# A change to a kernel

A Trainium2 kernel in raw Bass for eight cores. Each change is traced through the code before it is run; then its result is given, and at the end why.

## The inputs

The reference program's inputs, by name, type and shape, before any split over the cores:

~~~text
x: float32 [2, 2048, 512]
ctx_768: float32 [2, 77, 384]
L0_xattn_norm_g: float32 [512]
L0_xattn_norm_b: float32 [512]
L0_xattn_tnorm_g: float32 [384]
L0_xattn_tnorm_b: float32 [384]
L0_xattn_Wq: float32 [512, 512]
L0_xattn_bq: float32 [512]
L0_xattn_Wk: float32 [384, 512]
L0_xattn_bk: float32 [512]
L0_xattn_Wv: float32 [384, 512]
L0_xattn_bv: float32 [512]
L0_ffn_U1: float32 [512, 128]
L0_ffn_V1: float32 [128, 2048]
L0_ffn_b1: float32 [2048]
L0_ffn_U2: float32 [2048, 128]
L0_ffn_V2: float32 [128, 512]
L0_ffn_b2: float32 [512]
~~~

## The kernel

This version passes the check below. Parts that the changes do not touch are left out, as marked.

~~~python
from contextlib import ExitStack
import numpy as np
import concourse.bass as bass
from concourse import mybir
ALU = mybir.AluOpType
ACT = mybir.ActivationFunctionType
AX = mybir.AxisListType
F32 = mybir.dt.float32
F32R = mybir.dt.float32r
P = 128
CORES = 8
EPS = 1e-5
HEADS = 16
DMA = 16
VECS = (("ng", 4), ("nb", 4), ("tg", 3), ("tb", 3), ("bq", 4), ("bk", 4), ("b1", 16))
def xattn_ffn(nc, x, ctx, vecs, rows, Wq, Wk, Wv, U1, V1, U2, V2, out):
    TB, D = x.shape
    N, L = ctx.shape
    F = V1.shape[1]
    RANK = V2.shape[0]
    HD = D // HEADS
    DC, LC, FC, TT = D // P, L // P, F // P, TB // P
    J = P // HD
    G = HEADS // J
    TH = TB // 2
    FP = FC // 2
    SCALE = float(HD) ** -0.5
    RING = 3
    HOLD = 3
    assert TB == 512 and D == 512 and RANK == P and J == 4 and DC == G
    with ExitStack() as stack:
        def sb(name, shape, dt=F32):
            return stack.enter_context(nc.sbuf_tensor(name, shape, dt))
        def sem(name):
            return stack.enter_context(nc.semaphore(name))
        xs = sb("xs", [P, TT, D])
        xn = sb("xn", [P, TT, D])
        x1 = sb("x1", [P, TT, D])
        xt = sb("xt", [P, DC, TB])
        wq = sb("wq", [P, G, DC * P])
        xth = sb("xth", [P, DC, TH], F32R)
        xtl = sb("xtl", [P, DC, TH], F32R)
        wqs = sb("wqs", [P, 2, G, DC * P], F32R)
        wk = sb("wk", [P, LC, D])
        wv = sb("wv", [P, LC, D])
        u1 = sb("u1", [P, DC, RANK])
        u1_chunks = sb("u1_chunks", [P, RANK])
        v1 = sb("v1", [P, F])
        u2 = sb("u2", [P, FC, RANK])
        v2 = sb("v2", [P, D])
        qh = sb("qh", [P, G, TB], F32R)
# ... lines 52 to 60 left out
        ones = sb("ones", [N, G, HD])
        w = sb("w", [N, 2, HEADS, TH])
        yt = sb("yt", [P, 2, G, TH])
        mid = sb("mid", [P, 2, TB], F32R)
        mid2 = sb("mid2", [P, 2, TB], F32R)
        v2s = sb("v2s", [P, 2, D], F32R)
        v1s = sb("v1s", [P, 2, F], F32R)
        row_v = sb("row_v", [N, D])
        row_o = sb("row_o", [P, D])
        vec = sb("vec", [P, sum(n for _, n in VECS)])
        ident = sb("ident", [P, P])
        select_raw = sb("select_raw", [P, G])
        mhalf = sb("mhalf", [P, 2])
        inv_d = sb("inv_d", [P, 1])
        bks = sb("bks", [P, G])
        table = sb("table", [P, 1])
        mneg = sb("mneg", [P, TT, P])
        mneg_t = sb("mneg_t", [P, TB], F32R)
        select = sb("select", [P, G, N], F32R)
        rinv = sb("rinv", [P, TT, HEADS])
        cst = sb("cst", [N, 6]); cmv = sb("cmv", [N, 2]); cvar = sb("cvar", [N, 1]); crs = sb("crs", [N, 1])
        st1 = sb("st1", [P, TT, 6]); mv1 = sb("mv1", [P, TT, 2]); var1 = sb("var1", [P, TT]); rs1 = sb("rs1", [P, TT])
        st2 = sb("st2", [P, TT, 6]); mv2 = sb("mv2", [P, TT, 2]); var2 = sb("var2", [P, TT]); rs2 = sb("rs2", [P, TT])
        y = xn
        u2s = wqs[:].rearrange("p s g (f r) -> p s (g f) r", r=RANK)
        hs = (qh, ql)
        x1b = xn
        x1t = xt
        sums = wk[:, 0, :].rearrange("p (a t) -> p a t", a=2)
        p_sb, mid_f = wk[:, 1, :], wk[:, 2, :]
        h = wv[:, 0:2, :]
        xo = xs
        col, at = {}, 0
        for name, n in VECS:
            col[name] = vec[:, at:at + n]
            at += n
        quad = stack.enter_context(nc.psum_tensor("quad", [P, J, 512], F32))
        high = [stack.enter_context(nc.psum_tensor(f"bank{i}", [P, 512], F32))[:] for i in range(J, 8)]
        bank = [quad[:, i, :] for i in range(J)] + high
        ctx_bank, key_bank, val_bank, mean_bank = bank[5], bank[4], bank[6], bank[5]
        turn_bank = [bank[0:2], bank[4:6]]
        q_bank = [[bank[6], bank[7], bank[6], bank[7]], [bank[7], bank[6], bank[7], bank[6]]]
        max_bank = [bank[0:4], [bank[4], bank[5], bank[4], bank[5]]]
        turned_max = [bank[0], bank[7]]
        y_bank = [[bank[4], bank[5]], [bank[5], bank[0]]]
        sum_bank = [bank[6], bank[6]]
        yb_bank = [[bank[7], bank[4]], [bank[3], bank[0]]]
        back_bank = [[bank[1], bank[2]], [bank[5], bank[3]]]
        p_bank = [bank[7], bank[0]]
        rsb_bank = [bank[1], bank[5]]
        h_bank = [bank[4], bank[7], bank[1]]
        u2_bank = [bank[2], bank[6]]
        out_bank = [bank[3], bank[0], bank[5], bank[2]]
        ctx_in = sem("ctx_in"); vec_in = sem("vec_in"); rowv_in = sem("rowv_in"); rowo_in = sem("rowo_in")
        x_in = [sem(f"x_in{t}") for t in range(TT)]
        wq_in = [sem(f"wq_in{g}") for g in range(G)]
        wk_in = [sem(f"wk_in{c}") for c in range(LC)]
        wv_in = sem("wv_in"); u1_in = sem("u1_in"); v1_in = sem("v1_in"); u2_in = sem("u2_in"); v2_in = sem("v2_in")
        out_done = sem("out_done")
        consts = sem("consts"); ident_done = sem("ident_done"); zeroed = sem("zeroed"); ones_done = sem("ones_done")
        select_sum = sem("select_sum"); select_done = sem("select_done")
        ctx_step = sem("ctx_step"); ctx_rstd = sem("ctx_rstd"); ctx_norm = sem("ctx_norm")
        ct_full = sem("ct_full"); ct_done = sem("ct_done")
        st1_done = sem("st1_done"); mv1_done = sem("mv1_done"); ln1_var = sem("ln1_var"); ln1_rstd = sem("ln1_rstd")
        norm_done = sem("norm_done"); xt_full = sem("xt_full"); xt_act = sem("xt_act"); xt_dve = sem("xt_dve")
        xth_done = sem("xth_done"); xtl_done = sem("xtl_done"); wq_hi = sem("wq_hi"); wq_lo = sem("wq_lo")
        k_full = sem("k_full"); bks_done = sem("bks_done"); kf_done = sem("kf_done")
        kh_done = sem("kh_done"); kbd_dve = sem("kbd_dve"); kbd_act = sem("kbd_act"); kl_done = sem("kl_done")
        v_full = sem("v_full"); v_done = sem("v_done")
        u1_sum = sem("u1_sum"); mean_full = sem("mean_full"); u1_done = sem("u1_done")
        q_full = sem("q_full"); q_hi = sem("q_hi"); q_lo = sem("q_lo")
        max_full = sem("max_full"); max_done = sem("max_done"); mt_full = sem("mt_full"); mt_done = sem("mt_done")
        sc_full = sem("sc_full"); exp_done = sem("exp_done")
        y_full = sem("y_full"); sum_full = sem("sum_full"); yt_done = sem("yt_done"); sums_done = sem("sums_done")
        sb_full = sem("sb_full"); yb_full = sem("yb_full"); rinv_done = sem("rinv_done"); div_done = sem("div_done")
        x1_done = sem("x1_done"); st2_done = sem("st2_done"); mv2_done = sem("mv2_done")
        ln2_var = sem("ln2_var"); ln2_rstd = sem("ln2_rstd"); rsb_full = sem("rsb_full")
        back_full = sem("back_full"); x1t_done = sem("x1t_done")
        p_full = sem("p_full"); p_copy = sem("p_copy"); mid_f_done = sem("mid_f_done"); mid_hi = sem("mid_hi")
        mid_done = sem("mid_done")
        v1_hi = sem("v1_hi"); v1_lo = sem("v1_lo"); u2_hi = sem("u2_hi"); u2_lo = sem("u2_lo")
        h_full = sem("h_full"); gelu_done = sem("gelu_done"); h_hi_act = sem("h_hi_act"); h_hi_dve = sem("h_hi_dve")
        h_lo = sem("h_lo"); h_used = sem("h_used")
        mid2_hi = sem("mid2_hi"); mid2_done = sem("mid2_done"); v2_hi = sem("v2_hi"); v2_lo = sem("v2_lo"); x1b_done = sem("x1b_done"); out_full = sem("out_full"); out_sum = sem("out_sum")
        def half_cols(half):
            return slice(TH * half, TH * (half + 1))
        def tile_cols(t):
            return slice(P * t, P * (t + 1))
        block = stack.enter_context(nc.Block())
        @block.sync
        def _(sp):
            sp.dma_start(c_raw[:], ctx).then_inc(ctx_in, DMA)
            for t in range(2):
                sp.dma_start(xs[:, t, :], x[P * t:P * (t + 1), :]).then_inc(x_in[t], DMA)
            sp.dma_start(vec[:], vecs).then_inc(vec_in, DMA)
            for c in range(LC):
                sp.dma_start(wk[:, c, :], Wk[:, c, :]).then_inc(wk_in[c], DMA)
            for g in range(G):
                sp.dma_start(wq[:, g, :], Wq[g]).then_inc(wq_in[g], DMA)
            for t in range(2, TT):
                sp.dma_start(xs[:, t, :], x[P * t:P * (t + 1), :]).then_inc(x_in[t], DMA)
            sp.dma_start(wv[:], Wv).then_inc(wv_in, DMA)
            sp.dma_start(row_v[:], rows[:, 0:D].to_broadcast([N, D])).then_inc(rowv_in, DMA)
            sp.dma_start(u1[:], U1).then_inc(u1_in, DMA)
            sp.dma_start(v1[:], V1).then_inc(v1_in, DMA)
            sp.dma_start(u2[:], U2).then_inc(u2_in, DMA)
# ... lines 167 to 173 left out
        def _(pe):
            def warm_up(n):
                pe.wait_ge(ident_done, 1)
                for _ in range(n):
                    pe.matmul(bank[7][:, 0:P], ident[:], ident[:], start=True, stop=True)
            def turn_context():
                pe.wait_ge(ctx_norm, 1)
                for c in range(LC):
                    mm = pe.transpose(ctx_bank[:, N * c:N * (c + 1)], c_nrm[:, P * c:P * (c + 1)], ident[0:N, 0:N])
                mm.then_inc(ct_full, 1)
            def turn(t):
                half, i = divmod(t, 2)
                pe.wait_ge(norm_done, t + 1)
                if t == 2:
                    pe.wait_ge(ct_done, LC)
                    pe.wait_ge(kf_done, 1)
                for c in range(DC):
                    o = turn_bank[half][c // 2]
                    at = TH * (c % 2) + P * i
                    mm = pe.transpose(o[:, at:at + P], xn[:, t, P * c:P * (c + 1)], ident[:])
                    if c % 2 == 1:
                        mm.then_inc(xt_full, 1)
            def keys(c):
                pe.wait_ge(wk_in[c], DMA)
                pe.wait_ge(ct_done, c + 1)
                for g in range(G):
                    mm = pe.matmul(key_bank[:, N * g:N * (g + 1)], wk[:, c, P * g:P * (g + 1)], c_t[:, c, :],
                                   start=(c == 0 and g == 0), stop=(c == LC - 1 and g == G - 1))
                if c == LC - 1:
                    mm.then_inc(k_full, 1)
            def values(c):
                if c == 0:
                    pe.wait_ge(wv_in, DMA)
                    pe.wait_ge(q_lo, G - 1)
                mm = pe.matmul(val_bank[0:N, :], c_t[:, c, :], wv[:, c, :], start=(c == 0), stop=(c == LC - 1))
                if c == LC - 1:
                    mm.then_inc(v_full, 1)
            def mean_u1():
                pe.wait_ge(u1_sum, 1)
                pe.wait_ge(xth_done, DC)
                pe.wait_ge(xt_dve, 4)
                pe.matmul(mean_bank[:, 0:RANK], inv_d[:].to_broadcast([P, P]), u1_chunks[:], start=True,
                          stop=True).then_inc(mean_full, 1)
            def project_q(half, g):
# ... lines 218 to 225 left out
                if half == 0:
                    for i, c in enumerate((0, 2, 1, 3)):
                        if g == 0:
                            pe.wait_ge(xt_dve if c >= 2 else xt_act, i // 2 + 1)
                        mm = pe.matmul(o[:, 0:TH], wq[:, g, P * c:P * (c + 1)], xt[:, c, 0:TH],
                                       start=(i == 0), stop=(i == DC - 1))
                else:
                    pe.wait_ge(wq_hi, g + 1)
                    for c in range(DC):
                        if g == 0:
                            pe.wait_ge(xth_done, c + 1)
                        pe.matmul(o[:, 0:TH], wqs[:, 0, g, P * c:P * (c + 1)], xth[:, c, :], start=(c == 0), stop=False)
                    pe.wait_ge(wq_lo, g + 1)
                    for c in range(DC):
                        pe.matmul(o[:, 0:TH], wqs[:, 1, g, P * c:P * (c + 1)], xth[:, c, :], start=False, stop=False)
                    if g == 0:
                        pe.wait_ge(xtl_done, 1)
                    for c in range(DC):
                        mm = pe.matmul(o[:, 0:TH], wqs[:, 0, g, P * c:P * (c + 1)], xtl[:, c, :], start=False,
                                       stop=(c == DC - 1))
                mm.then_inc(q_full, 1)
            def max_pass(half, g, k):
                t, s = 2 * half + k, 2 * g + k
# ... lines 249 to 252 left out
                if half == 1 and s == 0:
                    pe.wait_ge(u1_done, 1)
                deep = 4 if half == 0 else 2
                if s >= deep:
                    pe.wait_ge(max_done, 2 * G * half + s + 1 - deep)
                pe.matmul(max_bank[half][s % 4][:, 0:J * N], qh[:, g, tile_cols(t)], kbd[:, g, :],
                          start=True, stop=True).then_inc(max_full, 1)
            def turn_max(half):
                pe.wait_ge(max_done, 2 * G * (half + 1))
                if half == 1:
                    pe.wait_ge(q_lo, 2 * G)
                for k in range(2):
                    mm = pe.transpose(turned_max[half][:, P * k:P * (k + 1)], mneg[:, 2 * half + k, :], ident[:])
                mm.then_inc(mt_full, 1)
            def scores(half, pair):
# ... lines 268 to 272 left out
                if half == 0 and pair == 0:
                    pe.wait_ge(select_done, 1)
                    pe.wait_ge(kl_done, 1)
                tokens = half_cols(half)
                for i in range(2):
                    g = 2 * pair + i
                    at = slice(TH * i, TH * (i + 1))
                    for j in range(J):
                        r = slice(HD * j, HD * (j + 1))
                        pe.matmul(quad[0:N, j, at], kbd[r, g, N * j:N * (j + 1)], qh[r, g, tokens], start=True, stop=False)
                    for j in range(J):
                        r = slice(HD * j, HD * (j + 1))
                        pe.matmul(quad[0:N, j, at], kl[r, g, :], qh[r, g, tokens], start=False, stop=False)
                    for j in range(J):
                        r = slice(HD * j, HD * (j + 1))
                        pe.matmul(quad[0:N, j, at], kbd[r, g, N * j:N * (j + 1)], ql[r, g, tokens], start=False, stop=False)
                    for j in range(J):
                        r = slice(HD * j, HD * (j + 1))
                        mm = pe.matmul(quad[0:N, j, at], select[r, g, :], mneg_t[r, tokens], start=False, stop=True)
                mm.then_inc(sc_full, 1)
            def weights_values(half, g):
# ... lines 294 to 310 left out
                    mm = pe.matmul(sum_bank[half][HD * j:HD * (j + 1), 0:TH], ones[:, g, :], w[:, half, hd, :],
                                   start=(g == 0), stop=(g == G - 1))
                if g == G - 1:
                    mm.then_inc(sum_full, 1)
            def turn_y(half):
                pe.wait_ge(sums_done, half + 1)
                for k in range(2):
                    mm = pe.transpose(sum_bank[half][:, P * k:P * (k + 1)], sums[:, half, P * k:P * (k + 1)], ident[:])
                mm.then_inc(sb_full, 1)
                pe.wait_ge(yt_done, 2 * half + 2)
                if half == 0:
                    pe.wait_ge(mt_done, 2)
                for k in range(2):
                    for g in range(G):
                        mm = pe.transpose(yb_bank[half][k][:, P * g:P * (g + 1)], yt[:, half, g, P * k:P * (k + 1)],
                                          ident[:])
                    mm.then_inc(yb_full, 1)
            def turn_back(t):
                half, k = divmod(t, 2)
                if half == 0:
                    pe.wait_ge(exp_done, 2 * G)
                pe.wait_ge(x1_done, t + 1)
                for c in range(DC):
                    mm = pe.transpose(back_bank[half][k][:, P * c:P * (c + 1)], x1[:, t, P * c:P * (c + 1)], ident[:])
                mm.then_inc(back_full, 1)
            def down1(half):
                pe.wait_ge(x1t_done, 2 * half + 2)
                if half == 0:
                    pe.wait_ge(u1_done, 1)
                for c in range(DC):
                    mm = pe.matmul(p_bank[half][:, 0:TH], u1[:, c, :], x1t[:, c, half_cols(half)],
                                   start=(c == 0), stop=(c == DC - 1))
                mm.then_inc(p_full, 1)
            def spread_rstd(half):
                pe.wait_ge(ln2_rstd, half + 1)
                for k in range(2):
                    t = 2 * half + k
                    mm = pe.matmul(rsb_bank[half][:, P * k:P * (k + 1)], rs2[:, t:t + 1].to_broadcast([P, P]), ident[:],
                                   start=True, stop=True)
                mm.then_inc(rsb_full, 1)
            def hidden(half, pair):
                n = FP * half + pair
                if pair == 0:
                    pe.wait_ge(mid_hi, half + 1)
                if n == 0:
                    pe.wait_ge(v1_lo, 4)
                if n >= RING:
                    pe.wait_ge(gelu_done, 2 * (n + 1 - RING))
                for i in range(2):
                    cols = slice(P * (2 * pair + i), P * (2 * pair + i + 1))
                    o = h_bank[n % RING][:, TH * i:TH * (i + 1)]
                    pe.matmul(o, v1s[:, 0, cols], mid[:, 0, half_cols(half)], start=True, stop=False)
                    pe.matmul(o, v1s[:, 1, cols], mid[:, 0, half_cols(half)], start=False, stop=False)
                    if pair == 0:
                        pe.wait_ge(mid_done, half + 1)
                    mm = pe.matmul(o, v1s[:, 0, cols], mid[:, 1, half_cols(half)], start=False, stop=True)
                mm.then_inc(h_full, 1)
            def down2_hi(half, pair):
# ... lines 369 to 376 left out
                for i in range(2):
                    f = 2 * pair + i
                    for part in range(2):
                        pe.matmul(o, u2s[:, part, f, :], hs[0][:, n % HOLD, TH * i:TH * (i + 1)],
                                  start=(f == 0 and part == 0), stop=False)
            def down2_lo(half, pair):
                n = FP * half + pair
                o = u2_bank[half][:, 0:TH]
                pe.wait_ge(h_lo, n + 1)
                for i in range(2):
                    f = 2 * pair + i
                    mm = pe.matmul(o, u2s[:, 0, f, :], hs[1][:, n % HOLD, TH * i:TH * (i + 1)],
                                   start=False, stop=(f == FC - 1))
                mm.then_inc(h_used, 1)
            def up2(t):
                pe.wait_ge(mid2_hi, t + 1)
                if t == 0:
                    pe.wait_ge(v2_lo, 1)
                    pe.wait_ge(mid_done, 2)
                pe.matmul(out_bank[t][:], mid2[:, 0, tile_cols(t)], v2s[:, 0, :], start=True, stop=False)
                pe.matmul(out_bank[t][:], mid2[:, 0, tile_cols(t)], v2s[:, 1, :], start=False, stop=False)
                pe.wait_ge(mid2_done, t + 1)
                pe.matmul(out_bank[t][:], mid2[:, 1, tile_cols(t)], v2s[:, 0, :], start=False, stop=True).then_inc(out_full, 1)
            warm_up(10)
            warm_up(1)
# ... lines 402 to 521 left out
        def _(act):
            def exp_table():
                act.wait_ge(consts, 1)
                act.activation(table[:], mhalf[:, 0:1], ACT.Exp)
            def gelu_table():
                act.activation(table[:], mhalf[:, 0:1], ACT.Gelu_apprx_tanh)
            def context():
                act.wait_ge(vec_in, DMA)
                act.wait_ge(ct_full, 1)
                for c in range(LC):
                    act.activation(c_t[:, c, :], ctx_bank[:, N * c:N * (c + 1)], ACT.Identity, bias=col["tb"][:, c:c + 1],
                                   scale=col["tg"][:, c:c + 1]).then_inc(ct_done, 1)
            def key_block(j):
                act.wait_ge(kh_done, 1)
                act.wait_ge(zeroed, 1)
                act.activation(kbd[HD * j:HD * (j + 1), :, N * j:N * (j + 1)], kh[HD * j:HD * (j + 1), :, :],
                               ACT.Copy).then_inc(kbd_act, 1)
            def turned():
                act.wait_ge(xt_full, 3)
                for c in range(2):
                    act.activation(xt[:, c, half_cols(0)], turn_bank[0][0][:, TH * c:TH * (c + 1)], ACT.Identity,
                                   bias=col["nb"][:, c:c + 1], scale=col["ng"][:, c:c + 1]).then_inc(xt_act, 1)
            def turned_hi(c):
                if c < 2:
                    act.wait_ge(xt_full, 7)
                else:
                    act.wait_ge(xt_dve, 4)
                act.activation(xth[:, c, :], turn_bank[1][c // 2][:, TH * (c % 2):TH * (c % 2 + 1)], ACT.Identity,
                               bias=col["nb"][:, c:c + 1], scale=col["ng"][:, c:c + 1]).then_inc(xth_done, 1)
            def query_weight_hi(g):
                act.wait_ge(wq_in[g], DMA)
                act.activation(wqs[:, 0, g, :], wq[:, g, :], ACT.Copy).then_inc(wq_hi, 1)
            def query(half, g):
                act.wait_ge(q_full, G * half + g + 1)
                act.activation(qh[:, g, half_cols(half)], q_bank[half][g][:, 0:TH], ACT.Identity,
                               bias=col["bq"][:, g:g + 1]).then_inc(q_hi, 1)
            def exponent(half, g):
                act.wait_ge(sc_full, 2 * half + g // 2 + 1)
                act.activation(w[:, half, J * g:J * (g + 1), :], quad[0:N, :, TH * (g % 2):TH * (g % 2 + 1)],
                               ACT.Exp).then_inc(exp_done, 1)
            def lift(half, i):
                act.wait_ge(y_full, 2 * half + i + 1)
                act.activation(yt[:, half, 2 * i:2 * i + 2, :], y_bank[half][i][:].rearrange("p (g t) -> p g t", g=2),
                               ACT.Copy).then_inc(yt_done, 1)
            def turned_back(t):
                half, k = divmod(t, 2)
                act.wait_ge(back_full, t + 1)
                act.activation(x1t[:, :, tile_cols(t)], back_bank[half][k][:].rearrange("p (c t) -> p c t", c=DC),
                               ACT.Copy).then_inc(x1t_done, 1)
            def copy_p(half):
                act.wait_ge(p_full, half + 1)
                act.activation(p_sb[:, half_cols(half)], p_bank[half][:, 0:TH], ACT.Copy).then_inc(p_copy, 1)
            def weight_hi(part):
                cols = slice(D * part, D * (part + 1))
                act.wait_ge(v1_in, DMA)
                act.activation(v1s[:, 0, cols], v1[:, cols], ACT.Copy).then_inc(v1_hi, 1)
            def weight3_hi():
                act.wait_ge(v2_in, DMA)
                act.activation(v2s[:, 0, :], v2[:], ACT.Copy).then_inc(v2_hi, 1)
            def weight2_hi(part):
                four = slice(4 * part, 4 * (part + 1))
                act.wait_ge(u2_in, DMA)
                act.wait_ge(q_full, G + part + 1)
                act.activation(u2s[:, 0, four, :], u2[:, four, :], ACT.Copy).then_inc(u2_hi, 1)
            def gelu(half, pair):
                n = FP * half + pair
                act.wait_ge(h_full, n + 1)
                if n >= 2:
                    act.wait_ge(h_lo, n - 1)
                for i in range(2):
                    f = 2 * pair + i
                    act.activation(h[:, n % 2, TH * i:TH * (i + 1)], h_bank[n % RING][:, TH * i:TH * (i + 1)],
                                   ACT.Gelu_apprx_tanh, bias=col["b1"][:, f:f + 1]).then_inc(gelu_done, 1)
            def round_h(pair):
                act.wait_ge(gelu_done, 2 * pair + 2)
                if pair >= HOLD:
                    act.wait_ge(h_used, pair + 1 - HOLD)
                act.activation(hs[0][:, pair % HOLD, :], h[:, pair % 2, :], ACT.Copy).then_inc(h_hi_act, 1)
            exp_table()
            context()
# ... lines 602 to 614 left out
            turned_hi(3)
            query(0, 3)
            query(1, 0)
            query(1, 1)
            weight2_hi(0)
            weight2_hi(1)
            query(1, 2)
            weight_hi(0)
            exponent(0, 0)
            exponent(0, 1)
            query(1, 3)
            weight2_hi(2)
            weight_hi(1)
            exponent(0, 2)
            exponent(0, 3)
            lift(0, 0)
            weight3_hi()
            weight_hi(2)
            exponent(1, 0)
            exponent(1, 1)
            weight2_hi(3)
            lift(0, 1)
            exponent(1, 2)
            exponent(1, 3)
            lift(1, 0)
            weight_hi(3)
            turned_back(0)
            turned_back(1)
            lift(1, 1)
            copy_p(0)
            gelu_table()
            gelu(0, 0)
            round_h(0)
            gelu(0, 1)
            turned_back(2)
            round_h(1)
            gelu(0, 2)
            round_h(2)
            gelu(0, 3)
            round_h(3)
            gelu(0, 4)
            round_h(4)
            turned_back(3)
            gelu(0, 5)
            gelu(0, 6)
            round_h(5)
            copy_p(1)
            round_h(6)
            gelu(0, 7)
            round_h(7)
            gelu(1, 0)
            gelu(1, 1)
            gelu(1, 2)
# ... lines 668 to 673 left out
        def _(dve):
            def select_sums():
                dve.wait_ge(ident_done, 1)
                dve.tensor_reduce(select_raw[:], ident[:].rearrange("p (j i) -> p i j", j=J)[:, 0:G, :], AX.X,
                                  ALU.add).then_inc(select_sum, 1)
            def context_stats():
                dve.wait_ge(ctx_in, DMA)
                dve.bn_stats(cst[:], c_raw[:]).then_inc(ctx_step, 1)
            def context_variance():
                dve.wait_ge(ctx_step, 1)
                dve.bn_aggr(cmv[:], cst[:]).then_inc(ctx_step, 1)
            def context_eps():
                dve.wait_ge(ctx_step, 2)
                dve.tensor_scalar(cvar[:], cmv[:, 1:2], EPS, None, ALU.add).then_inc(ctx_step, 1)
            def context_normalise():
                dve.wait_ge(ctx_rstd, 1)
                dve.tensor_scalar(c_nrm[:], c_raw[:], cmv[:, 0:1], crs[:], ALU.subtract, ALU.mult).then_inc(ctx_norm, 1)
            def key_bias():
                dve.wait_ge(vec_in, DMA)
                dve.tensor_scalar(bks[:], col["bk"], SCALE, None, ALU.mult).then_inc(bks_done, 1)
            def keys_out():
                dve.wait_ge(k_full, 1)
                dve.wait_ge(bks_done, 1)
                dve.scalar_tensor_tensor(out=kf[:], in0=key_bank[:, 0:G * N].rearrange("p (g n) -> p g n", g=G), scalar=SCALE,
                                         in1=bks[:].unsqueeze(2).to_broadcast([P, G, N]), op0=ALU.mult,
                                         op1=ALU.add).then_inc(kf_done, 1)
            def keys_hi():
                dve.wait_ge(kf_done, 1)
                dve.tensor_copy(kh[:], kf[:]).then_inc(kh_done, 1)
            def key_block(j):
                dve.wait_ge(kh_done, 1)
                dve.wait_ge(zeroed, 1)
                dve.tensor_copy(kbd[HD * j:HD * (j + 1), :, N * j:N * (j + 1)],
                                kh[HD * j:HD * (j + 1), :, :]).then_inc(kbd_dve, 1)
            def u1_sums():
                dve.wait_ge(u1_in, DMA)
                dve.tensor_reduce(u1_chunks[:], u1[:].rearrange("p c n -> p n c"), AX.X, ALU.add).then_inc(u1_sum, 1)
            def u1_centred():
                dve.wait_ge(mean_full, 1)
                dve.tensor_tensor(u1[:], u1[:], mean_bank[:, 0:RANK].unsqueeze(1).to_broadcast([P, DC, RANK]),
                                  ALU.subtract).then_inc(u1_done, 1)
            def values_out():
                dve.wait_ge(v_full, 1)
                dve.wait_ge(rowv_in, DMA)
                dve.tensor_tensor(vs[:], val_bank[0:N, :], row_v[:], ALU.add).then_inc(v_done, 1)
            def stats1(t):
                dve.wait_ge(x_in[t], DMA)
                dve.bn_stats(st1[:, t, :], xs[:, t, :]).then_inc(st1_done, 1)
            def aggregate1(t):
                dve.wait_ge(st1_done, t + 1)
                dve.bn_aggr(mv1[:, t, :], st1[:, t, :]).then_inc(mv1_done, 1)
            def variance1(t):
                dve.wait_ge(mv1_done, t + 1)
                dve.tensor_scalar(var1[:, t:t + 1], mv1[:, t, 1:2], 1.0 + EPS, EPS * EPS, ALU.mult, ALU.add).then_inc(ln1_var, 1)
            def normalise(t):
                dve.wait_ge(ln1_rstd, t + 1)
                dve.tensor_scalar(xn[:, t, :], xs[:, t, :], mv1[:, t, 0:1], rs1[:, t:t + 1], ALU.subtract,
                                  ALU.mult).then_inc(norm_done, 1)
            def turned(half):
                dve.wait_ge(xt_full, 4 * half + 4)
                for c in range(2, DC):
                    dve.tensor_scalar(xt[:, c, half_cols(half)], turn_bank[half][1][:, TH * (c - 2):TH * (c - 1)],
                                      col["ng"][:, c:c + 1], col["nb"][:, c:c + 1], ALU.mult, ALU.add).then_inc(xt_dve, 1)
            def turned_low(c):
                dve.wait_ge(xth_done, 2)
                dve.tensor_scalar(xt[:, c, TH:TB], turn_bank[1][0][:, TH * c:TH * (c + 1)],
                                  col["ng"][:, c:c + 1], col["nb"][:, c:c + 1], ALU.mult, ALU.add).then_inc(xt_dve, 1)
            def tokens_lo():
                dve.wait_ge(xth_done, DC)
                dve.wait_ge(xt_dve, 6)
                dve.tensor_tensor(xtl[:], xt[:, :, TH:TB], xth[:], ALU.subtract).then_inc(xtl_done, 1)
            def query_lo(half, g):
                n = G * half + g
                dve.wait_ge(q_hi, n + 1)
                dve.scalar_tensor_tensor(out=ql[:, g, half_cols(half)], in0=q_bank[half][g][:, 0:TH],
                                         scalar=col["bq"][:, g:g + 1], in1=qh[:, g, half_cols(half)], op0=ALU.add,
                                         op1=ALU.subtract).then_inc(q_lo, 1)
            def reduce_max(half, g, k):
                t, s = 2 * half + k, 2 * g + k
                if s == 0 and half == 0:
                    dve.wait_ge(zeroed, 2)
                dve.wait_ge(max_full, 2 * G * half + s + 1)
                dve.tensor_reduce(mneg[:, t, g:g + HD * (J - 1) + 1:HD],
                                  max_bank[half][s % 4][:, 0:J * N].rearrange("p (j n) -> p j n", j=J), AX.X, ALU.max,
                                  negate=True).then_inc(max_done, 1)
            def turned_max_copy(half):
                dve.wait_ge(mt_full, half + 1)
                dve.tensor_copy(mneg_t[:, half_cols(half)], turned_max[half][:, 0:TH]).then_inc(mt_done, 1)
            def sums_copy(half):
                dve.wait_ge(sum_full, half + 1)
                dve.tensor_copy(sums[:, half, :], sum_bank[half][:, 0:TH]).then_inc(sums_done, 1)
            def invert(half):
                dve.wait_ge(sb_full, half + 1)
                for k in range(2):
                    dve.reciprocal(rinv[:, 2 * half + k, :].rearrange("p (g j) -> p g j", j=J),
                                   sum_bank[half][:, P * k:P * (k + 1)].rearrange("p (j i) -> p i j", j=J)[:, 0:G, :]).then_inc(rinv_done, 1)
            def divide(t):
                half, k = divmod(t, 2)
                dve.wait_ge(rinv_done, t + 1)
                dve.wait_ge(yb_full, t + 1)
                dve.tensor_tensor(y[:, t, :].rearrange("p (h d) -> p h d", d=HD),
                                  yb_bank[half][k][:].rearrange("p (h d) -> p h d", d=HD),
                                  rinv[:, t, :].unsqueeze(2).to_broadcast([P, HEADS, HD]), ALU.mult).then_inc(div_done, 1)
            def residual(t):
                dve.wait_ge(div_done, t + 1)
                dve.tensor_tensor(x1[:, t, :], xs[:, t, :], y[:, t, :], ALU.add).then_inc(x1_done, 1)
            def stats2(t):
                dve.wait_ge(x1_done, t + 1)
                dve.bn_stats(st2[:, t, :], x1[:, t, :]).then_inc(st2_done, 1)
            def aggregate2(t):
                dve.wait_ge(st2_done, t + 1)
                dve.bn_aggr(mv2[:, t, :], st2[:, t, :]).then_inc(mv2_done, 1)
            def variance2(half):
                two = slice(2 * half, 2 * half + 2)
                dve.wait_ge(mv2_done, 2 * half + 2)
                dve.tensor_scalar(var2[:, two], mv2[:, two, 1], EPS, None, ALU.add).then_inc(ln2_var, 1)
            def middle(half):
                cols = half_cols(half)
                dve.wait_ge(p_copy, half + 1)
                dve.wait_ge(rsb_full, half + 1)
                dve.tensor_tensor(mid_f[:, cols], rsb_bank[half][:, 0:TH], p_sb[:, cols], ALU.mult).then_inc(mid_f_done, 1)
            def middle_hi(half):
                cols = half_cols(half)
                dve.wait_ge(mid_f_done, half + 1)
                dve.tensor_copy(mid[:, 0, cols], mid_f[:, cols]).then_inc(mid_hi, 1)
            def middle_lo(half):
                cols = half_cols(half)
                dve.wait_ge(mid_hi, half + 1)
                dve.tensor_tensor(mid[:, 1, cols], mid_f[:, cols], mid[:, 0, cols], ALU.subtract).then_inc(mid_done, 1)
            def split_hi(pair):
                n = FP + pair
                dve.wait_ge(gelu_done, 2 * n + 2)
                dve.wait_ge(h_used, n + 1 - HOLD)
                dve.tensor_copy(hs[0][:, n % HOLD, :], h[:, n % 2, :]).then_inc(h_hi_dve, 1)
            def split(half, pair):
                n = FP * half + pair
                dve.wait_ge(h_hi_dve if half else h_hi_act, pair + 1)
                dve.tensor_tensor(hs[1][:, n % HOLD, :], h[:, n % 2, :], hs[0][:, n % HOLD, :],
                                  ALU.subtract).then_inc(h_lo, 1)
            def middle2(t):
                half = t // 2
                dve.wait_ge(h_used, FP * (half + 1))
                at = P * (t % 2)
                dve.tensor_copy(mid2[:, 0, tile_cols(t)], u2_bank[half][:, at:at + P]).then_inc(mid2_hi, 1)
            def middle2_lo(t):
                at = P * (t % 2)
                dve.wait_ge(mid2_hi, t + 1)
                dve.tensor_tensor(mid2[:, 1, tile_cols(t)], u2_bank[t // 2][:, at:at + P], mid2[:, 0, tile_cols(t)],
                                  ALU.subtract).then_inc(mid2_done, 1)
            def result(t):
                dve.wait_ge(x1b_done, t + 1)
                dve.wait_ge(out_full, t + 1)
                dve.tensor_tensor(xo[:, t, :], out_bank[t][:], x1b[:, t, :], ALU.add).then_inc(out_sum, 1)
# ... lines 827 to 872 left out
            query_lo(1, 0)
            reduce_max(1, 0, 0)
            turned_max_copy(0)
            reduce_max(1, 0, 1)
            query_lo(1, 1)
            reduce_max(1, 1, 0)
            query_lo(1, 2)
            reduce_max(1, 1, 1)
            reduce_max(1, 2, 0)
            reduce_max(1, 2, 1)
            query_lo(1, 3)
            reduce_max(1, 3, 0)
            reduce_max(1, 3, 1)
            turned_max_copy(1)
            sums_copy(0)
            invert(0)
            divide(0)
            divide(1)
            residual(0)
            residual(1)
            stats2(0)
            stats2(1)
            aggregate2(0)
            sums_copy(1)
            aggregate2(1)
            variance2(0)
            middle(0)
            middle_hi(0)
            invert(1)
            middle_lo(0)
            divide(2)
            residual(2)
            divide(3)
            residual(3)
            split(0, 0)
            stats2(2)
            aggregate2(2)
            split(0, 1)
            stats2(3)
            aggregate2(3)
            variance2(1)
            split(0, 2)
            split(0, 3)
            split(0, 4)
            split(0, 5)
            middle(1)
            middle_hi(1)
            middle_lo(1)
            split(0, 6)
            split(0, 7)
            split_hi(0)
            split(1, 0)
            split_hi(1)
            split(1, 1)
            middle2(0)
            split_hi(2)
            middle2(1)
            split(1, 2)
            split_hi(3)
            split(1, 3)
            split_hi(4)
            split(1, 4)
            middle2_lo(0)
            split_hi(5)
            split(1, 5)
            split_hi(6)
            split(1, 6)
            split_hi(7)
            middle2_lo(1)
            split(1, 7)
            result(0)
            middle2(2)
# ... lines 945 to 951 left out
        def _(pool):
            def constants():
                pool.memset(mhalf[:], -0.5).then_inc(consts, 1)
                pool.memset(ident[:], 0.0).then_inc(consts, 1)
                pool.memset(inv_d[:], 1.0 / D)
            def identity():
                pool.wait_ge(consts, 2)
                pool.affine_select(out=ident[:], in_=ident[:], compare_op=ALU.not_equal, fill=1.0, base=0,
                                   pattern=[[-1, P]], channel_multiplier=1).then_inc(ident_done, 1)
            def clear_keys():
                pool.memset(kbd[:].bitcast(F32), 0.0).then_inc(zeroed, 1)
            def clear_maxima():
                pool.memset(mneg[:], 0.0).then_inc(zeroed, 1)
            def context_rstd():
                pool.wait_ge(ctx_step, 3)
                pool.tensor_tensor(crs[:], cvar[:], mhalf[0:N, 0:1], ALU.pow).then_inc(ctx_rstd, 1)
            def rstd1(t):
                pool.wait_ge(ln1_var, t + 1)
                pool.tensor_tensor(rs1[:, t:t + 1], var1[:, t:t + 1], mhalf[:, 0:1], ALU.pow).then_inc(ln1_rstd, 1)
            def rstd2(half):
                two = slice(2 * half, 2 * half + 2)
                pool.wait_ge(ln2_var, half + 1)
                pool.tensor_tensor(rs2[:, two], var2[:, two], mhalf[:], ALU.pow).then_inc(ln2_rstd, 1)
            def ones_columns():
                pool.memset(ones[:], 0.0).then_inc(zeroed, 1)
                pool.wait_ge(zeroed, 3)
                for g in range(G):
                    pool.memset(ones[:, g, g:g + 1], 1.0).then_inc(ones_done, 1)
            def selector():
                pool.wait_ge(select_sum, 1)
                pool.tensor_copy(select[:], select_raw[:].unsqueeze(2).to_broadcast([P, G, N])).then_inc(select_done, 1)
            def keys_lo():
                pool.wait_ge(kh_done, 1)
                pool.tensor_tensor(kl[:], kf[:], kh[:], ALU.subtract).then_inc(kl_done, 1)
            def query_weight_lo(g):
                pool.wait_ge(wq_hi, g + 1)
                pool.tensor_tensor(wqs[:, 1, g, :], wq[:, g, :], wqs[:, 0, g, :], ALU.subtract).then_inc(wq_lo, 1)
            def weight_lo(part):
                cols = slice(D * part, D * (part + 1))
                pool.wait_ge(v1_hi, part + 1)
                pool.tensor_tensor(v1s[:, 1, cols], v1[:, cols], v1s[:, 0, cols], ALU.subtract).then_inc(v1_lo, 1)
            def weight3_lo():
                pool.wait_ge(v2_hi, 1)
                pool.tensor_tensor(v2s[:, 1, :], v2[:], v2s[:, 0, :], ALU.subtract).then_inc(v2_lo, 1)
            def weight2_lo(part):
                four = slice(4 * part, 4 * (part + 1))
                pool.wait_ge(u2_hi, part + 1)
                pool.tensor_tensor(u2s[:, 1, four, :], u2[:, four, :], u2s[:, 0, four, :], ALU.subtract).then_inc(u2_lo, 1)
            def bias2(t):
                if t == 0:
                    pool.wait_ge(rowo_in, DMA)
                pool.wait_ge(x1_done, t + 1)
                pool.tensor_tensor(x1b[:, t, :], x1[:, t, :], row_o[:], ALU.add).then_inc(x1b_done, 1)
            constants()
            identity()
            context_rstd()
            rstd1(0)
            clear_keys()
            rstd1(1)
            query_weight_lo(0)
            rstd1(2)
            clear_maxima()
            rstd1(3)
            ones_columns()
            query_weight_lo(1)
            keys_lo()
            query_weight_lo(2)
            selector()
            weight2_lo(0)
            query_weight_lo(3)
            weight_lo(0)
            weight2_lo(1)
            weight3_lo()
            weight2_lo(2)
            weight_lo(1)
            weight_lo(2)
            bias2(0)
            weight2_lo(3)
            weight_lo(3)
            rstd2(0)
            bias2(1)
            rstd2(1)
            bias2(2)
            bias2(3)
def build():
    nc = bass.Bass("TRN2", target_bir_lowering=False, num_devices=CORES)
    shapes = [("x", (512, 512)), ("ctx", (77, 384)), ("vecs", (P, sum(n for _, n in VECS))), ("rows", (1, 1024)),
              ("Wq", (4, P, 512)), ("Wk", (P, 3, 512)), ("Wv", (P, 3, 512)), ("U1", (P, 4, 128)), ("V1", (P, 2048)),
              ("U2", (P, 16, 128)), ("V2", (P, 512))]
    args = [nc.dram_tensor(f"in_{n}", s, F32, kind="ExternalInput").ap() for n, s in shapes]
    args.append(nc.dram_tensor("out", (512, 512), F32, kind="ExternalOutput").ap())
    xattn_ffn(nc, *args)
    return nc
def kernel(**inputs):
    from concourse.bass_utils import run_bass_kernel_spmd
    a = {n: np.asarray(v) for n, v in inputs.items()}
    att, ffn = "L0_xattn_", "L0_ffn_"
    x, ctx = a["x"], a["ctx_768"]
    B, T, D = x.shape
    per_batch = CORES // B
    TB = T // per_batch
    def chunked(w):
        return w.reshape(-1, P, w.shape[1]).transpose(1, 0, 2)
# ... lines 1055 to 1065 left out
    for c in range(CORES):
        b, i = divmod(c, per_batch)
        maps.append({"in_x": np.ascontiguousarray(x[b, TB * i:TB * (i + 1)]), "in_ctx": np.ascontiguousarray(ctx[b]), **shared})
    r = run_bass_kernel_spmd(build(), maps, core_ids=list(range(CORES)))
    return np.stack([r.results[c]["out"] for c in range(CORES)]).reshape(B, T, D)
~~~

## The check

Each version is built for the chip and then run in the instruction-level simulator with its race detector on. The run must end, and the outputs must be finite and agree with the reference within bounds. A version can fail by a data race, a semaphore race, a deadlock, NaN or inf, wrong values, a read of memory that it has not written, or a refusal by the build. The simulator fills memory that was never written with NaN and refuses most reads of bytes that still belong to an earlier tile.

## Change 1, to the kernel above

~~~diff
--- before.py
+++ after.py
@@ -84,8 +84,8 @@
         y = xn
         u2s = wqs[:].rearrange("p s g (f r) -> p s (g f) r", r=RANK)
         hs = (qh, ql)
+        u1s = mid2[:].rearrange("p s (c r) -> p s c r", r=RANK)
         x1b = xn
-        x1t = xt
         sums = wk[:, 0, :].rearrange("p (a t) -> p a t", a=2)
         p_sb, mid_f = wk[:, 1, :], wk[:, 2, :]
         h = wv[:, 0:2, :]
@@ -135,7 +135,7 @@
         sb_full = sem("sb_full"); yb_full = sem("yb_full"); rinv_done = sem("rinv_done"); div_done = sem("div_done")
         x1_done = sem("x1_done"); st2_done = sem("st2_done"); mv2_done = sem("mv2_done")
         ln2_var = sem("ln2_var"); ln2_rstd = sem("ln2_rstd"); rsb_full = sem("rsb_full")
-        back_full = sem("back_full"); x1t_done = sem("x1t_done")
+        back_full = sem("back_full"); x1t_done = sem("x1t_done"); x1l_done = sem("x1l_done"); u1_hi = sem("u1_hi"); u1_lo = sem("u1_lo")
         p_full = sem("p_full"); p_copy = sem("p_copy"); mid_f_done = sem("mid_f_done"); mid_hi = sem("mid_hi")
         mid_done = sem("mid_done")
         v1_hi = sem("v1_hi"); v1_lo = sem("v1_lo"); u2_hi = sem("u2_hi"); u2_lo = sem("u2_lo")
@@ -334,12 +334,17 @@
                     mm = pe.transpose(back_bank[half][k][:, P * c:P * (c + 1)], x1[:, t, P * c:P * (c + 1)], ident[:])
                 mm.then_inc(back_full, 1)
             def down1(half):
+                o = p_bank[half][:, 0:TH]
                 pe.wait_ge(x1t_done, 2 * half + 2)
                 if half == 0:
-                    pe.wait_ge(u1_done, 1)
+                    pe.wait_ge(u1_lo, 1)
                 for c in range(DC):
-                    mm = pe.matmul(p_bank[half][:, 0:TH], u1[:, c, :], x1t[:, c, half_cols(half)],
-                                   start=(c == 0), stop=(c == DC - 1))
+                    pe.matmul(o, u1s[:, 0, c, :], xth[:, c, :], start=(c == 0), stop=False)
+                for c in range(DC):
+                    pe.matmul(o, u1s[:, 1, c, :], xth[:, c, :], start=False, stop=False)
+                pe.wait_ge(x1l_done, 2 * half + 2)
+                for c in range(DC):
+                    mm = pe.matmul(o, u1s[:, 0, c, :], xtl[:, c, :], start=False, stop=(c == DC - 1))
                 mm.then_inc(p_full, 1)
             def spread_rstd(half):
                 pe.wait_ge(ln2_rstd, half + 1)
@@ -566,8 +571,15 @@
             def turned_back(t):
                 half, k = divmod(t, 2)
                 act.wait_ge(back_full, t + 1)
-                act.activation(x1t[:, :, tile_cols(t)], back_bank[half][k][:].rearrange("p (c t) -> p c t", c=DC),
+                if t == 0:
+                    act.wait_ge(q_full, 2 * G)
+                if t == 2:
+                    act.wait_ge(p_full, 1)
+                act.activation(xth[:, :, P * k:P * (k + 1)], back_bank[half][k][:].rearrange("p (c t) -> p c t", c=DC),
                                ACT.Copy).then_inc(x1t_done, 1)
+            def down_weight_hi():
+                act.wait_ge(u1_done, 1)
+                act.activation(u1s[:, 0], u1[:], ACT.Copy).then_inc(u1_hi, 1)
             def copy_p(half):
                 act.wait_ge(p_full, half + 1)
                 act.activation(p_sb[:, half_cols(half)], p_bank[half][:, 0:TH], ACT.Copy).then_inc(p_copy, 1)
@@ -638,6 +650,7 @@
             exponent(1, 3)
             lift(1, 0)
             weight_hi(3)
+            down_weight_hi()
             turned_back(0)
             turned_back(1)
             lift(1, 1)
@@ -783,6 +796,11 @@
             def aggregate2(t):
                 dve.wait_ge(st2_done, t + 1)
                 dve.bn_aggr(mv2[:, t, :], st2[:, t, :]).then_inc(mv2_done, 1)
+            def back_lo(t):
+                half, k = divmod(t, 2)
+                dve.wait_ge(x1t_done, t + 1)
+                dve.tensor_tensor(xtl[:, :, P * k:P * (k + 1)], back_bank[half][k][:].rearrange("p (c t) -> p c t", c=DC),
+                                  xth[:, :, P * k:P * (k + 1)], ALU.subtract).then_inc(x1l_done, 1)
             def variance2(half):
                 two = slice(2 * half, 2 * half + 2)
                 dve.wait_ge(mv2_done, 2 * half + 2)
@@ -896,6 +914,8 @@
             sums_copy(1)
             aggregate2(1)
             variance2(0)
+            back_lo(0)
+            back_lo(1)
             middle(0)
             middle_hi(0)
             invert(1)
@@ -911,6 +931,8 @@
             stats2(3)
             aggregate2(3)
             variance2(1)
+            back_lo(2)
+            back_lo(3)
             split(0, 2)
             split(0, 3)
             split(0, 4)
@@ -983,6 +1005,9 @@
             def keys_lo():
                 pool.wait_ge(kh_done, 1)
                 pool.tensor_tensor(kl[:], kf[:], kh[:], ALU.subtract).then_inc(kl_done, 1)
+            def down_weight_lo():
+                pool.wait_ge(u1_hi, 1)
+                pool.tensor_tensor(u1s[:, 1], u1[:], u1s[:, 0], ALU.subtract).then_inc(u1_lo, 1)
             def query_weight_lo(g):
                 pool.wait_ge(wq_hi, g + 1)
                 pool.tensor_tensor(wqs[:, 1, g, :], wq[:, g, :], wqs[:, 0, g, :], ALU.subtract).then_inc(wq_lo, 1)
@@ -1021,6 +1046,7 @@
             query_weight_lo(3)
             weight_lo(0)
             weight2_lo(1)
+            down_weight_lo()
             weight3_lo()
             weight2_lo(2)
             weight_lo(1)
~~~

### Trace

1. Hunks in order.
 - Aliases: `u1s` is a view of `mid2` ([P,2,512] F32R as [P,2,4,128]); `x1t` is removed.
 - Semaphores: `x1l_done`, `u1_hi`, `u1_lo` are added.
 - `down1`: four fp32 matmuls become twelve F32R ones over `u1s`, `xth`, `xtl`; waits on `u1_lo` and `x1l_done`; output stays in `p_bank[half]` (bank 7, bank 0).
 - `turned_back`: writes `xth[:, :, P*k:P*(k+1)]`, with `q_full` 8 at t=0 and `p_full` 1 at t=2.
 - `down_weight_hi` (ACT): defined, and called after `weight_hi(3)`.
 - `back_lo` (DVE): defined; reads `back_bank` and `xth`, writes `xtl`, increments `x1l_done`.
 - DVE list: `back_lo(0)`, `back_lo(1)` after `variance2(0)`; `back_lo(2)`, `back_lo(3)` after `variance2(1)`.
 - `down_weight_lo` (Pool): defined, and called after `weight2_lo(1)`.

2. Shapes. `u1s[:, 0]` is [P,4,128], like `u1`. `xth[:, :, 0:128]` is [P,4,128], like `back_bank` rearranged with c=4. The two k slices fill TH=256 columns. In `down1`, `u1s[:, 0, c, :]` is 128x128 and `xth[:, c, :]` is 128x256, so the output is 256 columns in one bank. `back_lo` takes one PSUM input and one SBUF input, which respects VectorE's single PSUM tensor input. The Pool subtraction touches only SBUF. No new storage is allocated.

3. Does `u1s` collide with `mid2`? The first `mid2` write is `middle2(0)`, behind `h_used` 8. The last reader of `u1s` is `down1(1)`. DVE passes `middle(1)` first, with `p_copy` 2, which follows `p_full` 2. That increment is on the last `down1(1)` matmul. The Trainium skill page "TensorE: Matmul & The Clock Gate" says matmuls complete in program order, so all reads of `u1s` are finished. In the other direction, nothing reads `mid2` as `mid2` before `mid2_hi`. Both parts of `u1s` are written before `u1_lo` 1.

4. Are the old `xth` and `xtl` free when overwritten? Their last readers are the `project_q(1, g)` matmuls, eight `q_full` increments in total. `turned_back(0)` waits for `q_full` 2*4=8. `tokens_lo` read `xth` before `xtl_done`, which precedes those matmuls. `back_lo(0)` waits `x1t_done` 1, and so stands behind the same point.

5. Half 1 overwrites the same columns. `turned_back(2)` waits `p_full` 1, after `down1(0)` has read `xth` and `xtl`; `down1(0)` itself waited for `x1l_done` 2, so the DVE reads of `xth` have finished. `turned_back(3)` follows on ACT behind the same wait. `back_lo(2)` needs `x1t_done` 3 and `back_lo(3)` needs 4. Memory ordering of this ring is covered.

6. New PSUM reader: `back_lo(0)` reads bank 1, and `rsb_bank[0]` is also bank 1. `spread_rstd(0)` waits only for `ln2_rstd` 1, which comes from `variance2(0)`, ahead of `back_lo(0)` on DVE. If PE issues `down1(0)` first, its `x1l_done` 2 wait covers this. The PE order lies in the omitted lines 402 to 521, so it stays open. The same question holds for bank 5 with `spread_rstd(1)` and `back_lo(2)`. Bank 2 as `u2_bank[0]` receives work only after `mid_hi`, which is later on DVE than `back_lo(1)`.

7. Pool order: `down_weight_lo` waits `u1_hi` 1, and ACT gives it after `weight_hi(3)`. Do ACT's printed calls before that need later Pool work? `weight_hi` and `weight2_hi` wait for DMAs and `q_full`; `exponent` waits `sc_full`, whose printed waits are `select_done` and `kl_done`, both from Pool calls ahead of `down_weight_lo`; `lift(1, 0)` waits `y_full` 3. None of the printed waits names `v2_lo`, `u2_lo`, `v1_lo` or `ln2_rstd`. Part of `weights_values` is left out, so only the printed side is judged. No cycle shows here.

8. DVE `back_lo(0)` and `back_lo(1)` before `middle(0)`: they need `x1t_done` 1 and 2. ACT reaches `turned_back(0)` and `turned_back(1)` after `down_weight_hi`, which needs `u1_done` 1. `max_pass` for half 1 also waits for `u1_done`, so it is given early. `back_full` 1 and 2 come from `x1_done` 1 and 2, from `residual(0)` and `residual(1)`, earlier on DVE. These can be met.

9. DVE `back_lo(2)` and `back_lo(3)` are the remaining pair. DVE order around them:
 `split(0, 0)`, `stats2(2)`, `aggregate2(2)`, `split(0, 1)`, `stats2(3)`, `aggregate2(3)`, `variance2(1)`, `back_lo(2)`, `back_lo(3)`, `split(0, 2)`, `split(0, 3)`.
 After `split(0, 1)`, `h_lo` stands at 2. `back_lo(2)` waits `x1t_done` 3; ACT runs `turned_back(2)` after `gelu(0, 1)`, so that can pass. `back_lo(3)` waits `dve.wait_ge(x1t_done, t + 1)` = 4.

10. Who gives `x1t_done` its fourth increment? Only `turned_back` increments it, once per call, so it is `turned_back(3)`. ACT order after `turned_back(2)`:
 `round_h(1)`, `gelu(0, 2)`, `round_h(2)`, `gelu(0, 3)`, `round_h(3)`, `gelu(0, 4)`, `round_h(4)`, `turned_back(3)`.
 The `gelu` wait is `if n >= 2: act.wait_ge(h_lo, n - 1)`:
 - n=2 needs `h_lo` 1, given by `split(0, 0)`.
 - n=3 needs `h_lo` 2, given by `split(0, 1)`.
 - n=4 needs `h_lo` 3, given only by `split(0, 2)`.

11. Could anything else raise `h_lo` to 3? The only increment is in `split`, on DVE. The third call is `split(0, 2)`, directly behind `back_lo(3)`. An engine's wait holds its sequencer, so `split(0, 2)` cannot pass `back_lo(3)`. Likewise on ACT, `turned_back(3)` cannot pass `gelu(0, 4)`. The ACT hunk adds only `down_weight_hi()`; it does not move `turned_back(3)`.

12. The cycle: DVE at `back_lo(3)` needs `x1t_done` 4, from ACT `turned_back(3)`. ACT at `gelu(0, 4)` needs `h_lo` 3, from DVE `split(0, 2)`, behind `back_lo(3)`. Both lists are printed here, so no omitted line is involved. Before the change DVE had no `x1t_done` wait at all, and the loop did not exist.

13. Remaining effects: PE then waits in `down1(1)` for `x1t_done` 4, or in a hidden layer stage for `gelu_done`. Pool can finish `rstd2(1)` and `bias2`. None of these can release either side.

14. Weighing. The cycle of step 12 holds on every schedule, with exact counts 3 and 4. The bank 1 and bank 5 question of step 6 depends on unseen PE order and is only a possibility. Arithmetic, shapes and storage hold. The forecast is that the run stops with DVE in `back_lo(3)` and ACT in `gelu(0, 4)`, a deadlock.

Verdict before the run: it deadlocks (chance of passing: 2 in 100).

### Result

The version deadlocked.

~~~text
DeadlockException: Deadlock detected!
simulate(): machine quiescent with 5 timeline(s) still parked — deadlock:
  Core 0: ACT waits for DVE, DVE waits for ACT.
  Core 0: ACT is stuck at I-997 (EventSemaphore, just before kernel.py:605): h_lo (Sem197) is 2 and must be >= 3. DVE I-1260 (TensorTensor, kernel.py:829) would add 1, but comes 3 instructions after I-1257, where DVE is stuck; 13 more instructions would add to it.
  Core 0: DVE is stuck at I-1257 (EventSemaphore, just before kernel.py:802): x1t_done (Sem180) is 3 and must be >= 4. ACT I-1004 (Activation, kernel.py:578) would add 1, but comes 7 instructions after I-997, where ACT is stuck.
  Core 0: PL is stuck at I-1432 (EventSemaphore, just after kernel.py:1029): barrier_Pool_Activation_PE_DVE_SP_gather (Sem96) is 0 and must be >= 4. ACT I-1423 (Drain, just after kernel.py:605) would add 1, but comes 64 instructions after I-997, where ACT is stuck; 3 more instructions would add to it.
  Core 0: SP is stuck at I-66 (EventSemaphore, just before kernel.py:171): out_sum (Sem205) is 0 and must be >= 1. DVE I-1328 (TensorTensor, kernel.py:844) would add 1, but comes 71 instructions after I-1257, where DVE is stuck; 3 more instructions would add to it.
  Core 0: PE is stuck at I-645 (EventSemaphore, just before kernel.py:393): h_lo (Sem197) is 2 and must be >= 3. DVE I-1260 (TensorTensor, kernel.py:829) would add 1, but comes 3 instructions after I-1257, where DVE is stuck; 13 more instructions would add to it.
~~~

## Trying a fix

Step 12 found it: DVE I-1257 is `back_lo(3)` with `x1t_done` at 3 of 4, and ACT I-997 is `gelu(0, 4)` with `h_lo` at 2 of 3. PE waits for `h_lo` too. `back_lo(3)` must follow `split(0, 2)`; behind `split(0, 4)` it still precedes every split needing later ACT work.

~~~diff
--- before.py
+++ after.py
@@ -933,8 +933,8 @@
             variance2(1)
             back_lo(2)
-            back_lo(3)
             split(0, 2)
             split(0, 3)
             split(0, 4)
+            back_lo(3)
             split(0, 5)
             middle(1)
~~~

`split(0, 2)` to `split(0, 4)` need `h_hi_act` up to 5, which ACT gives by `round_h(4)`, before `turned_back(3)`. `split(0, 5)` stays behind `back_lo(3)`, so `down1(1)` gets `x1l_done` 4 before `gelu(0, 6)` matters. No count changes. The remaining risk is `spread_rstd(1)` overwriting bank 5 before `back_lo(2)` reads it, if the left-out PE order puts it ahead of `down1(1)`; that is unlikely. Chance of passing: 84 in 100.

The patched version passed the check.

The pass confirms that the deadlock is gone and no race on bank 5 was reported; the patched version was not run on a chip. The patch cures the fault and adds no wait. It gives up running `back_lo(3)` ahead of three splits. Directly behind `split(0, 2)` the printed cycle is broken as well, but the left-out PE order could matter there. The forecast's "unlikely" about `spread_rstd(1)` was a guess at that order. Its sentence that `down1(1)` gets `x1l_done` 4 "before `gelu(0, 6)` matters" is not supported: `gelu(0, 6)` waits for `h_lo` 5, from `split(0, 4)`, and no printed wait puts it after `back_lo(3)`. What the place must keep is `back_lo(3)` ahead of `middle(1)`, whose wait for `p_copy` 2 needs `down1(1)` and so `x1l_done` 4.

## Why change 1 failed

The deciding rule comes from the code: each engine meets its waits in list order, so a wait is satisfiable only if its increment does not depend on a call behind it. Before the change DVE reached `split(0, 2)` without needing `turned_back(3)`; its first wait that needs that call is in `split(0, 5)`, whose `h_hi_act` 6 comes from `round_h(5)`, behind `turned_back(3)` on ACT. A chip would hang too (not run). The Trainium skill page "Debugging Trainium Hangs" names an unsatisfiable set of semaphore waits as a cause of kernel hangs.

The trace in hindsight. Steps 10 to 12 decided it, and the run confirms their counts.

One sentence of step 13 is false: "PE then waits in `down1(1)` for `x1t_done` 4, or in a hidden layer stage for `gelu_done`". PE stands at `h_lo` 2 against 3. The printed PE wait on `h_lo` is in `down2_lo`, with n + 1 = 3 for n = 2. The same step's claim that Pool can finish agrees with Pool standing at the closing barrier.

Step 6 left banks 1 and 5 open because the PE order is left out. Bank 2 in that step also leans on the partly unseen `down2_hi`. The patched version passes with the same `back_lo` reads, so no such race was reported in the simulator.

To carry over. When a call with a new wait is inserted into one engine's list, find the call that gives the needed count and check its own waits and every wait ahead of it on its own engine. None may need, directly or through the waits of other engines, an increment that comes behind the inserted call, as `gelu(0, 4)` did with `split(0, 2)`.
